# A change to a kernel

A Trainium2 kernel in raw Bass. Each change is traced through the code before it is run; then its result is given, and at the end why.

## The inputs

The reference program's inputs, by name, type and shape:

~~~text
x: float32 [1250, 1024]
src: int32 [21250]
dst: int32 [21250]
edge_type_8: int32 [21250]
L0_gnn_weight: float32 [8, 1024, 1024]
L0_gnn_root: float32 [1024, 1024]
L0_gnn_bias: float32 [1024]
L0_gnn_w_gate: float32 [2048, 1024]
L0_gnn_b_gate: float32 [1024]
L0_ffn_gate_w: float32 [8, 1024]
L0_ffn_w1: float32 [8, 1024, 256]
L0_ffn_w2: float32 [8, 256, 1024]
L0_ffn_w3: float32 [8, 1024, 256]
~~~

## The kernel

This version passes the check below. Parts that the changes do not touch are left out, as marked.

~~~python
import numpy as np
import concourse.bass as bass
from concourse import mybir
from contextlib import ExitStack
F32 = mybir.dt.float32
F32R = mybir.dt.float32r
BF16 = mybir.dt.bfloat16
I32 = mybir.dt.int32
U32 = mybir.dt.uint32
ALU = mybir.AluOpType
ACT = mybir.ActivationFunctionType
AX = mybir.AxisListType
P = 128
BANK = 512
# ... lines 15 to 35 left out
def build_program(nc, x, src, dst, edge_type, weight, root, bias, w_gate, b_gate,
                  gate_w, w1, w2, w3, out):
    s = shapes(x, src, weight, w1, gate_w)
    N, D, R, X, H, NT, NP, KC, HC = (s[k] for k in ("N", "D", "R", "X", "H", "NT", "NP", "KC", "HC"))
    E, EFULL, EREST, ECOLS, ET, MT, MTE = (
# ... lines 41 to 46 left out
    with ExitStack() as ctx:
        psum = [ctx.enter_context(nc.psum_tensor(f"bank{i}", [P, BANK], F32)) for i in range(8)]
        def sem(name):
            return ctx.enter_context(nc.semaphore(name))
# ... lines 51 to 54 left out
            def put(self, name, shape, dt):
                n = size[dt] * int(np.prod(shape[1:]))
                n = -(-n // 32) * 32
                assert self.at + n <= self.end, (name, self.at + n - self.end)
                t = nc.alloc_sbuf_tensor_at(name, shape, dt, offset=self.at)
                self.at += n
                return t
        KB = 1024
# ... lines 63 to 71 left out
        ident = keep.put("ident", [P, P], F32)
# ... lines 73 to 89 left out
        XN2 = dram("XN2", (NP, D))
# ... lines 91 to 113 left out
        before = z2t.put("before", [P, NT, ECOLS], F32)
# ... lines 115 to 165 left out
        YB, PLACE_BANK, COUNT_BANK = 4, psum[6], psum[7]
# ... lines 167 to 172 left out
        w_hi, w_lo = sem("w_hi_written"), sem("w_lo_written")
# ... lines 174 to 182 left out
        with nc.Block() as block:
            @block.sync
            def _(sp):
                def load(r, h, q, first=False):
                    n = r * 8 + h * 4 + q
                    if not first:
                        sp.wait_ge(w_lo, n - 1)
# ... lines 190 to 232 left out
            def _(act):
                def split_hi(r, h, q, first=False):
# ... lines 235 to 239 left out
                    nc.scalar.activation(whi[h][:, 2 * q:2 * q + 2, :], place, ACT.Copy).then_inc(w_hi, 1)
                def evacuate(r, h, j, first=False):
                    m = r * 2 * NT + h * NT + j
                    slot = (h * NT + j) % YB
                    act.wait_ge(y_ready, m + 1)
                    if not (first and h * NT + j < YB):
                        act.wait_ge(y_out[slot], 16 * (r * (2 * NT // YB) + (h * NT + j) // YB))
                    nc.scalar.activation(yout[:, slot], psum[slot][:], ACT.Copy).then_inc(y_evac, 1)
# ... lines 248 to 251 left out
                def x_hi(j):
                    for n in (2 * j, 2 * j + 1):
                        g = n % 2
                        act.wait_ge(tr_done, n + 1)
                        nc.scalar.activation(xhi[:, 4 * g:4 * g + 4, j * P:(j + 1) * P],
                                             psum[4 + n % 4][:].rearrange("p (k n) -> p k n", k=4),
                                             ACT.Copy).then_inc(hi_done, 1)
# ... lines 259 to 285 left out
            def _(dve):
                v = nc.vector
                def split_lo(r, h, q):
                    dve.wait_ge(w_hi, r * 8 + h * 4 + q + 1)
                    v.tensor_tensor(wlo[h][:, 2 * q:2 * q + 2, :], staged(r, h, q)[0],
                                    whi[h][:, 2 * q:2 * q + 2, :].bitcast(F32), ALU.subtract).then_inc(w_lo, 1)
# ... lines 292 to 365 left out
                def normalize(g):
# ... lines 367 to 381 left out
                    for j in range(a, b):
                        v.tensor_scalar(x_tile(j), x_tile(j), mean[:, j:j + 1], rstd[:, j:j + 1],
                                        ALU.subtract, ALU.mult).then_inc(norm_ready, 1)
                def x_lo(*tiles):
                    for n in (n for j in tiles for n in (2 * j, 2 * j + 1)):
# ... lines 387 to 389 left out
                        v.tensor_tensor(xlo[at], psum[4 + n % 4][:].rearrange("p (k n) -> p k n", k=4),
                                        xhi[at].bitcast(F32), ALU.subtract).then_inc(lo_done, 1)
# ... lines 392 to 443 left out
            def _(pool):
                built = sem("built")
                nc.gpsimd.memset(ident[:], 0.0).then_inc(built, 1)
# ... lines 447 to 467 left out
                for t in range(ET):
                    nc.gpsimd.indirect_dma_start(
                        out=edge_w[:, t:t + 1], out_offset=None, in_=INV,
                        in_offset=bass.IndirectOffsetOnAxis(ap=edge_key[:, t:t + 1], axis=0)).then_inc(w_gathered, 16)
                for j in range(NT):
                    pool.dma_start(acc[:, j * D:(j + 1) * D], bias.partition_broadcast(P)).then_inc(acc_set, 16)
# ... lines 474 to 476 left out
            def _(pe):
                def product(r, h, j, first=False):
                    m = r * 2 * NT + h * NT + j
                    slot = (h * NT + j) % YB
# ... lines 481 to 485 left out
                    for k in range(KC):
                        if j == 0 and k % 2 == 0:
                            pe.wait_ge(w_lo, r * 8 + h * 4 + k // 2 + 1)
# ... lines 489 to 543 left out
        GR, HR, SR = 5, 3, 4
# ... lines 545 to 550 left out
        w_hi, w_lo, w_free = sem("w3_hi_written"), sem("w3_lo_written"), sem("w3_half_used")
# ... lines 552 to 571 left out
        with nc.Block() as block:
            @block.sync
            def _(sp):
                def load(g, q):
                    n = 4 * (g - 1) + q
                    if n >= 2:
                        sp.wait_ge(w_lo, n - 1)
                    w = root if g < 2 else w_gate[D:2 * D, :]
                    sp.dma_start(stage[:, q % 2], w_rows(w, q, g % 2)).then_inc(w_in[q % 2], 16)
                for g in range(4):
                    for j in range(NT):
# ... lines 583 to 585 left out
                        if j == 2 and g == 3:
                            sp.wait_ge(w_lo, 12)
# ... lines 588 to 601 left out
            def _(pool):
                for t in range(ET + 1):
                    if t < ET:
                        if t >= GR:
                            pool.wait_ge(g_used, t - GR + 1)
                        nc.gpsimd.indirect_dma_start(
                            out=gath[:, t % GR], out_offset=None, in_=Y,
                            in_offset=bass.IndirectOffsetOnAxis(ap=edge_row[:, t:t + 1], axis=0)).then_inc(g_in[t % GR], 16)
# ... lines 610 to 615 left out
            def _(act):
                def split_hi(g, q):
# ... lines 618 to 622 left out
                    nc.scalar.activation(whi[0][:, 2 * q:2 * q + 2, :], stage[:, q % 2], ACT.Copy).then_inc(w_hi, 1)
                def edges_hi(t):
# ... lines 625 to 627 left out
                    nc.scalar.activation(ghi[:, t % HR], gath[:, t % GR], ACT.Copy,
                                         scale=edge_w[:, t:t + 1]).then_inc(g_hi, 1)
                def evacuate(g, j):
                    act.wait_ge(y_ready, g * NT + j + 1)
                    if g * NT + j >= 2:
                        act.wait_ge(y_out[j % 2], 16 * (g * (NT // 2) + j // 2))
                    nc.scalar.activation(yout[:, j % 2], psum[j % 2][:], ACT.Copy).then_inc(y_evac, 1)
# ... lines 635 to 642 left out
            def _(dve):
                v = nc.vector
                def split_lo(g, q):
                    dve.wait_ge(w_hi, 4 * (g - 1) + q + 1)
                    v.tensor_tensor(wlo[0][:, 2 * q:2 * q + 2, :], stage[:, q % 2],
                                    whi[0][:, 2 * q:2 * q + 2, :].bitcast(F32), ALU.subtract).then_inc(w_lo, 1)
                def edges_lo(t):
                    dve.wait_ge(g_hi, t + 1)
                    v.scalar_tensor_tensor(glo[:, t % GR], gath[:, t % GR], edge_w[:, t:t + 1],
                                           ghi[:, t % HR].bitcast(F32), ALU.mult, ALU.subtract).then_inc(g_lo, 1)
# ... lines 653 to 672 left out
            def _(pe):
                def product(g, j, k):
                    if k == 0 and g * NT + j >= 2:
                        pe.wait_ge(y_evac, g * NT + j - 1)
                    if g and j == 0 and k % 2 == 0:
                        pe.wait_ge(w_lo, 4 * (g - 1) + k // 2 + 1)
# ... lines 679 to 686 left out
                def edges(t):
# ... lines 688 to 693 left out
                    for c in range(2):
                        bank = psum[2 + 2 * (n % 3) + c]
                        cols = slice(c * BANK, (c + 1) * BANK)
# ... lines 697 to 736 left out
        w_hi, w_lo = sem("wg_hi_written"), sem("wg_lo_written")
# ... lines 738 to 746 left out
        with nc.Block() as block:
            @block.sync
            def _(sp):
# ... lines 750 to 759 left out
                def load(n):
                    if n >= 6:
                        sp.wait_ge(w_lo, n - 5)
# ... lines 763 to 767 left out
                sp.dma_start(gw_rows[0:X, :], gate_w).then_inc(small_in, 16)
# ... lines 769 to 776 left out
                for j in range(NT + 1):
# ... lines 778 to 789 left out
                    sp.dma_start(XN2[d * P:(d + 1) * P, :], xn2[:, d % 2]).then_inc(xn2_out[d % 2], 16)
# ... lines 791 to 794 left out
            def _(pool):
                pool.wait_ge(rows_in, 16)
                for j in range(NT):
# ... lines 798 to 800 left out
                    nc.gpsimd.tensor_tensor(th[:, i], th[:, i], xn[:, i], ALU.subtract).then_inc(diff_done, 1)
# ... lines 802 to 805 left out
            def _(act):
                def split_hi(n):
# ... lines 808 to 810 left out
                    nc.scalar.activation(wghi[:, 2 * q:2 * q + 2, h * HALF:(h + 1) * HALF], place,
                                         ACT.Copy).then_inc(w_hi, 1)
                def u_part(j):
                    for g in range(2):
# ... lines 815 to 817 left out
                        nc.scalar.activation(uhi[:, j % 2, g * BANK:(g + 1) * BANK], psum[g][:],
                                             ACT.Copy).then_inc(uhi_done, 1)
# ... lines 820 to 822 left out
                    nc.scalar.activation(th[:, j % 2], u[:, j % 2], ACT.Tanh).then_inc(th_done, 1)
                def xt_part(j):
                    for g in range(2):
# ... lines 826 to 828 left out
                        nc.scalar.activation(xn2t[:, 4 * g:4 * g + 4, :],
                                             psum[g][:].rearrange("p (k n) -> p k n", k=4),
                                             ACT.Copy).then_inc(tx_evac, 1)
# ... lines 832 to 837 left out
                nc.scalar.activation(gw_t[:], psum[7][:, 0:KC * X].rearrange("p (k e) -> p k e", e=X),
                                     ACT.Copy).then_inc(gwt_evac, 1)
# ... lines 840 to 847 left out
            def _(dve):
                v = nc.vector
                step = chain(dve)
                def split_lo(n):
                    h, q = n // 4, n % 4
                    dve.wait_ge(w_hi, n + 1)
                    at = (slice(None), slice(2 * q, 2 * q + 2), slice(h * HALF, (h + 1) * HALF))
                    v.tensor_tensor(wglo[at], wg_staged(n)[0], wghi[at].bitcast(F32), ALU.subtract).then_inc(w_lo, 1)
# ... lines 856 to 858 left out
                def u_low(j):
                    for g in range(2):
                        dve.wait_ge(uhi_done, 2 * j + g + 1)
                        at = (slice(None), j % 2, slice(g * BANK, (g + 1) * BANK))
                        v.tensor_tensor(ulo[at], psum[g][:], uhi[at].bitcast(F32), ALU.subtract).then_inc(ulo_done, 1)
                def x_norm(j):
                    i = j % 2
                    dve.wait_ge(x_in[i], 16 * (j // 2 + 1))
                    v.tensor_scalar(xn[:, i], xr[:, i], mean[:, j:j + 1], rstd[:, j:j + 1],
                                    ALU.subtract, ALU.mult).then_inc(xn_done, 1)
                def finish(j):
# ... lines 870 to 898 left out
                    v.tensor_scalar(xn2[:, i], x1[:, i], ag2[:, 0:1], rs[:, 3:4],
                                    ALU.subtract, ALU.mult).then_inc(xn2_done, 1)
# ... lines 901 to 920 left out
            def _(pe):
# ... lines 922 to 933 left out
                def turn_x(j, free):
                    turn(j, xn2, xn2_done, free, tx_done)
                def gate(j, c):
# ... lines 937 to 940 left out
                    for k in range(KC):
                        if j == 0 and k % 2 == 0:
                            pe.wait_ge(w_lo, 4 * c + k // 2 + 1)
                        at, cols = slice(k * P, (k + 1) * P), slice(c * BANK, (c + 1) * BANK)
# ... lines 945 to 949 left out
                def logits(j):
                    pe.wait_ge(tx_evac, 2 * (j + 1))
                    pe.wait_ge(gwt_evac, 1)
                    for k in range(KC):
                        ins = pe.matmul(LOGITS[:, j * X:(j + 1) * X], xn2t[:, k], gw_t[:, k],
                                        start=(k == 0), stop=(k == KC - 1))
# ... lines 956 to 958 left out
                for k in range(KC):
                    ins = pe.transpose(psum[7][:, k * X:(k + 1) * X], gw_rows[0:X, k * P:(k + 1) * P], ident[0:X, 0:X])
                ins.then_inc(gwt_done, 1)
                for j in range(NT):
# ... lines 963 to 965 left out
                    if j >= 2:
                        turn_x(j - 2, lambda g: [(ulo_done, 2 * min(j + 1, NT - 1) + g + 1)])
# ... lines 968 to 970 left out
                for j in (NT - 2, NT - 1):
                    turn_x(j, lambda g: [(tx_evac, 2 * (j - 1) + g + 1)])
                    logits(j)
        z5 = Zone(OFF_T, LIMIT - OFF_T)
        C2 = 2 * NT
        lg = z5.put("lg", [P, NT, X], F32)
        pr = z5.put("pr", [P, NT, X], F32)
# ... lines 978 to 982 left out
        oh_e = z5.put("oh_e", [P, X, C2], BF16)
        bef = z5.put("bef", [P, X, C2], F32)
        wit = z5.put("wit", [P, X, C2], F32)
        ce = z5.put("ce", [P, 4, X], F32)
        ce_i = z5.put("ce_i", [P, 2, X], I32)
        ones_e = z5.put("ones_e", [P, C2], F32)
        pos = z5.put("pos", [P, C2], F32)
        pos_i = z5.put("pos_i", [P, 3, C2], I32)
        p_lo = z5.put("p_lo", [P, C2], F32)
        p_hi = z5.put("p_hi", [P, C2], F32)
        tok_f = z5.put("tok_f", [P, NT], F32)
        poh_lo = z5.put("poh_lo", [P, C2, P], F32R)
        tok_s = z5.put("tok_s", [P, MTE], F32)
        tok_i = z5.put("tok_i", [P, MTE], I32)
# ... lines 997 to 1003 stand in the diff
        te = z5.put("te", [P, 2, MTE], F32)
        tile_expert = z5.put("tile_expert", [P, MTE], I32)
        tile_slot = z5.put("tile_slot", [P, MTE], I32)
        first_tile = z5.put("first_tile", [P, X], I32)
        rt_lg, rt_exp, rt_oh, rt_tot, rt_rank, rt_poh, rt_tok, rt_idx, rt_ready = (
            sem("shifted_logits_ready"), sem("exp_done"), sem("expert_onehot_ready"), sem("expert_totals_done"),
# ... lines 1010 to 1068 stand in the diff
                    at = slice(j * P, min(N, (j + 2) * P))
                    sp.dma_start(out[at, :], X1[at, :]).then_inc(out_stored, 16)
                sp.wait_ge(out_stored, 16 * (NT // 2))
            @block.gpsimd
            def _(pool):
                nc.gpsimd.iota(tok_f[:], pattern=[[P, NT]], base=1, channel_multiplier=1,
# ... lines 1075 to 1085 stand in the diff
                    if i >= 1:
                        pool.wait_ge(ye_out[(i - 1) % 2], 16 * ((i - 1) // 2 + 1))
# ... lines 1088 to 1199 stand in the diff
                step = chain(dve)
                def flat(t):
                    return t.rearrange("p a b -> p (a b)")
                step(v.tensor_reduce(red[:, 0, :], LOGITS[:, 0:NT * X].rearrange("p (j e) -> p j e", e=X), AX.X, ALU.max))
                v.tensor_tensor(lg[:], LOGITS[:, 0:NT * X].rearrange("p (j e) -> p j e", e=X),
                                red[:, 0, :].unsqueeze(2).to_broadcast([P, NT, X]), ALU.subtract).then_inc(rt_lg, 1)
                dve.wait_ge(rt_exp, 1)
                step(v.tensor_reduce(red[:, 1, :], pr[:], AX.X, ALU.add))
                step(v.reciprocal(red[:, 2, :], red[:, 1, :]))
                step(v.tensor_tensor(pr[:], pr[:], red[:, 2, :].unsqueeze(2).to_broadcast([P, NT, X]), ALU.mult))
                for j in range(NT):
                    ins = v.max(top[:, j, :], pr[:, j, :])
                step(ins)
# ... lines 1213 to 1216 left out
                step(v.tensor_scalar(past[:, 0:1], lanes[:], float(LASTP), float(X), ALU.is_ge, ALU.mult))
                step(v.tensor_scalar(sel_f[:, NT - 1, :], sel_f[:, NT - 1, :], past[:, 0:1], None, ALU.add))
                for e in range(X):
# ... lines 1220 to 1223 left out
                TOT = psum[4][:, 0:X * C2].rearrange("p (e c) -> p e c", e=X)
                for e in range(X):
                    ins = v.tensor_tensor_scan(bef[:, e, :], ones_e[:], TOT[:, e, :], 0.0, ALU.mult, ALU.add)
                step(ins)
                step(v.tensor_copy(ce[:, 0, :], bef[:, :, C2 - 1]))
                step(v.tensor_tensor(bef[:], bef[:], TOT, ALU.subtract))
# ... lines 1230 to 1232 left out
                step(v.tensor_tensor_scan(ce[:, 2, :], ones_e[:, 0:X], ce[:, 1, :], 0.0, ALU.mult, ALU.add))
                step(v.tensor_tensor(ce[:, 3, :], ce[:, 2, :], ce[:, 1, :], ALU.subtract))
                step(v.tensor_scalar(te[:, 0, :], iota[:, 0:MTE], float(P), None, ALU.mult))
                step(v.memset(te[:, 1, :], 0.0))
                for e in range(1, X):
                    step(v.scalar_tensor_tensor(te[:, 1, :], te[:, 0, :], ce[:, 3, e:e + 1], te[:, 1, :],
                                                ALU.is_ge, ALU.add))
                step(v.tensor_copy(tile_expert[:], te[:, 1, :]))
                step(v.tensor_scalar(tile_slot[:], tile_expert[:], 1, None, ALU.bitwise_and))
                v.tensor_scalar(first_tile[:], ce[:, 3, :], 1.0 / P, None, ALU.mult).then_inc(rt_ready, 1)
                dve.wait_ge(rt_rank, 1)
                step(v.tensor_tensor(wit[:], bef[:], psum[5][:, 0:X * C2].rearrange("p (e c) -> p e c", e=X), ALU.add))
                step(v.tensor_tensor(wit[:], wit[:], ce[:, 3, :].unsqueeze(2).to_broadcast([P, X, C2]), ALU.add))
                step(v.tensor_tensor(wit[:], wit[:], oh_e[:], ALU.mult))
                step(v.tensor_reduce(pos[:], wit[:].rearrange("p e c -> p c e"), AX.X, ALU.add))
                step(v.tensor_scalar(past[:, 1:2], past[:, 0:1], float(P * 256 // X), None, ALU.mult))
                step(v.tensor_scalar(pos[:, C2 - 2:C2], pos[:, C2 - 2:C2], past[:, 1:2], None, ALU.add))
# ... lines 1250 to 1257 left out
                v.tensor_tensor(sc[:, 1], top[:, :, 0:2], sc[:, 0].bitcast(F32), ALU.subtract)
                step(v.tensor_tensor(tile_hot[:], iota[:, 0:MTE].unsqueeze(1).to_broadcast([P, C2, MTE]),
                                     p_hi[:].unsqueeze(2).to_broadcast([P, C2, MTE]), ALU.is_equal))
                for n, val in enumerate((tok_c[:], sc[:, 0].bitcast(F32), sc[:, 1].bitcast(F32))):
                    v.tensor_tensor(place_val[:, :, n], tile_hot[:],
                                    flat(val).unsqueeze(2).to_broadcast([P, C2, MTE]), ALU.mult)
                for c in range(C2):
                    v.tensor_scalar(poh_lo[:, c], iota[:, 0:P], p_lo[:, c:c + 1], None,
                                    ALU.is_equal).then_inc(rt_poh, 1)
                dve.wait_ge(rt_tok, 1)
                step(v.tensor_scalar(tok_s[:], psum[7][:, 0:MTE], -1.0, 0.0, ALU.add, ALU.max))
                v.tensor_copy(tok_i[:], tok_s[:]).then_inc(rt_idx, 1)
                step(v.tensor_copy(score[:, 1], psum[7][:, 2 * MTE:3 * MTE]))
                step(v.tensor_scalar(lane_row[:], lanes[:], float(NP + 1), None, ALU.add))
                step(v.tensor_tensor(score[:, 0], psum[7][:, MTE:2 * MTE], score[:, 1], ALU.add))
# ... lines 1273 to 1341 stand in the diff
                pe.matmul(psum[4][:, 0:X * C2], ones[:], oh_e[:].rearrange("p e c -> p (e c)"),
                          start=True, stop=True).then_inc(rt_tot, 1)
                pe.matmul(psum[5][:, 0:X * C2], tri[:], oh_e[:].rearrange("p e c -> p (e c)"),
                          start=True, stop=True).then_inc(rt_rank, 1)
                for c in range(C2):
                    pe.wait_ge(rt_poh, c + 1)
# ... lines 1348 to 1414 stand in the diff
    import numpy as _np
    import concourse.bacc as _bacc
    from concourse import mybir as _mybir
    from concourse.bass_utils import run_bass_kernel_spmd as _run
    nc = _bacc.Bacc("TRN2", target_bir_lowering=False, num_devices=1)
    arrays, args = {}, []
    for name in _INS:
        a = _np.ascontiguousarray(inputs[name])
        arrays[f"in_{name}"] = a
        args.append(nc.dram_tensor(f"in_{name}", a.shape, _mybir.dt.from_np(a.dtype), kind="ExternalInput").ap())
    result = nc.dram_tensor("result", inputs["x"].shape, _mybir.dt.float32, kind="ExternalOutput").ap()
    build_program(nc, *args, result)
    r = _run(nc, [arrays], core_ids=[0])
    return r.results[0]["result"]
~~~

## The check

Each version is built for the chip and then run in the instruction-level simulator with its race detector on. The run must end, and the outputs must be finite and agree with the reference within bounds. A version can fail by a data race, a semaphore race, a deadlock, NaN or inf, wrong values, a read of memory that it has not written, or a refusal by the build. The simulator fills memory that was never written with NaN and refuses most reads of bytes that still belong to an earlier tile.

## Change 1, to the kernel above

~~~diff
--- before.py
+++ after.py
@@ -997,7 +997,6 @@
         tok_c = z5.put("tok_c", [P, NT, 2], F32)
         sc = z5.put("sc", [P, 2, NT, 2], F32R)
         score = z5.put("score", [P, 2, MTE], F32)
-        tile_score = z5.put("tile_score", [P, 2], F32)
         lane_row = z5.put("lane_row", [P, 1], F32)
         add_s = z5.put("add_s", [P, 2, MTE], F32)
         add_i = z5.put("add_i", [P, MTE], I32)
@@ -1010,59 +1009,55 @@
             sem("expert_ranks_done"), sem("token_onehots_ready"), sem("tokens_placed"), sem("token_index_ready"),
             sem("tile_expert_ready"))
         rt_iota = sem("token_numbers_ready")
-        w13_at = z5.at
-        w13hi = [z5.put(f"w13hi{i}", [P, KC, 2 * H], F32R) for i in range(2)]
-        w13lo = [z5.put(f"w13lo{i}", [P, KC, 2 * H], F32R) for i in range(2)]
-        w2hi = [z5.put(f"w2hi{i}", [P, HC, D], F32R) for i in range(2)]
-        w2lo = [z5.put(f"w2lo{i}", [P, HC, D], F32R) for i in range(2)]
-        raw_at = z5.at
-        raw13 = z5.put("raw13", [P, 2, KC, 2 * H], F32)
-        raw2 = z5.put("raw2", [P, 2, HC, D], F32)
-        xg = z5.put("xg", [P, 2, D], F32)
+        w13hi = z5.put("w13hi", [P, 2, KC, 2 * H], F32R)
+        w13lo = z5.put("w13lo", [P, 2, KC, 2 * H], F32R)
+        w2hi = z5.put("w2hi", [P, 2, HC, D], F32R)
+        w2lo = z5.put("w2lo", [P, 2, HC, D], F32R)
+        raw13 = z5.put("raw13", [P, KC, 2 * H], F32)
+        raw2 = z5.put("raw2", [P, HC, D], F32)
+        GX = 4
+        late_at = z5.at
+        xg = z5.put("xg", [P, GX, D], F32)
         xthi = z5.put("xthi", [P, 2, D], F32R)
         xtlo = z5.put("xtlo", [P, 2, D], F32R)
-        tile_hot = nc.alloc_sbuf_tensor_at("tile_hot", [P, C2, MTE], F32, offset=z5.at)
-        place_val = nc.alloc_sbuf_tensor_at("place_val", [P, C2, 3, MTE], F32R, offset=z5.at + 4 * C2 * MTE)
-        tanh_h = z5.put("tanh_h", [P, H], F32)
-        act_a = z5.put("act_a", [P, H], F32)
+        xraw = z5.put("xraw", [P, 2, D], F32)
+        tile_hot = nc.alloc_sbuf_tensor_at("tile_hot", [P, C2, MTE], F32, offset=late_at + 16 * KB)
+        place_val = nc.alloc_sbuf_tensor_at("place_val", [P, C2, 3, MTE], F32R,
+                                            offset=late_at + 16 * KB + 4 * C2 * MTE)
+        assert 16 * C2 * MTE <= 24 * KB
+        h_raw = z5.put("h_raw", [P, 2, 2 * H], F32)
+        gate_s = z5.put("gate_s", [P, 2, H], F32)
+        prod_s = z5.put("prod_s", [P, 2, H], F32)
         act_g = z5.put("act_g", [P, 2, H], F32)
         gthi = z5.put("gthi", [P, 2, H], F32R)
         gtlo = z5.put("gtlo", [P, 2, H], F32R)
+        gt_raw = z5.put("gt_raw", [P, H], F32)
         ye = z5.put("ye", [P, 2, D], F32)
-        raw_in = [sem(f"expert_loaded{i}") for i in range(2)]
-        experts_here, tiles_split = sem("experts_here"), sem("tiles_split")
-        ab_hi = [sem(f"w13_hi_written{c}") for c in range(2)]
-        ab_lo = [sem(f"w13_lo_written{c}") for c in range(2)]
-        c_hi, c_lo = sem("w2_hi_written"), sem("w2_lo_written")
-        xg_in = [sem(f"tokens_gathered{i}") for i in range(2)]
-        xt_done, xt_hi, xt_lo = sem("xt_done"), sem("xt_hi"), sem("xt_lo")
-        h_done, ht_done, a_done, g_done = sem("h_done"), sem("h_tanh_done"), sem("h_silu_done"), sem("g_done")
-        gt_done, gt_hi, gt_lo = sem("gt_done"), sem("gt_hi"), sem("gt_lo")
-        ye_done, ye_evac, ye_out = sem("ye_done"), [sem(f"ye_evacuated{i}") for i in range(2)], [
-            sem(f"ye_stored{i}") for i in range(2)]
-        assert (MT - 3) % 2 == 0 and HC == 2 and 2 * H == BANK
-        score_ready, score_here, out_stored = sem("scores_placed"), sem("tile_scores_here"), sem("out_stored")
+        raw13_in, raw2_in = sem("w13_loaded"), sem("w2_loaded")
+        w13_hi, w13_ready = sem("w13_hi_written"), [sem(f"w13_split{c}") for c in range(2)]
+        w2_hi, w2_ready = sem("w2_hi_written"), sem("w2_split")
+        hidden_done, out_done = sem("hidden_tiles_done"), sem("output_tiles_done")
+        xg_in = [sem(f"tokens_gathered{i}") for i in range(GX)]
+        xt_done, xt_hi, xt_raw, xt_lo = sem("xt_done"), sem("xt_hi"), sem("xt_read"), sem("xt_lo")
+        h_tanh, h_read, s_done, p_done, g_done = (
+            sem("h_tanh_done"), sem("h_read"), sem("h_sigmoid_done"), sem("h_product_done"), sem("g_done"))
+        gt_done, gt_hi, gt_read, gt_lo = sem("gt_done"), sem("gt_hi"), sem("gt_read"), sem("gt_lo")
+        ye_done, ye_evac = sem("ye_done"), [sem(f"ye_evacuated{i}") for i in range(2)]
+        ye_out = [sem(f"ye_stored{i}") for i in range(2)]
+        assert HC == 2 and 2 * H == BANK
+        score_ready, out_stored = sem("scores_placed"), sem("out_stored")
         with nc.Block() as block:
             @block.sync
             def _(sp):
-                sp.sem_inc(tiles_split, 1)
                 for e in range(X):
-                    i = e % 2
-                    if e == 2:
-                        sp.wait_ge(raw_in[0], 48)
-                        sp.sem_inc(experts_here, 1)
-                        sp.wait_ge(rt_ready, 1)
-                    if e >= 2:
-                        sp.wait_ge(raw_in[1 - i], 48 * ((e - 1) // 2 + 1))
-                        sp.sem_inc(experts_here, 1)
-                        used = sp.value_load(first_tile[0:1, e - 1:e], min_val=0, max_val=MT)
-                        sp.wait_ge(tiles_split, used + 1)
+                    if e >= 1:
+                        sp.wait_ge(w13_ready[1], e)
                     for n, w in enumerate((w1, w3)):
-                        sp.dma_start(raw13[:, i, :, n * H:(n + 1) * H],
-                                     w[e].rearrange("(k p) n -> p k n", p=P)).then_inc(raw_in[i], 16)
-                    sp.dma_start(raw2[:, i], w2[e].rearrange("(k p) n -> p k n", p=P)).then_inc(raw_in[i], 16)
-                sp.wait_ge(raw_in[(X - 1) % 2], 48 * ((X - 1) // 2 + 1))
-                sp.sem_inc(experts_here, 1)
+                        sp.dma_start(raw13[:, :, n * H:(n + 1) * H],
+                                     w[e].rearrange("(k p) n -> p k n", p=P)).then_inc(raw13_in, 16)
+                    if e >= 1:
+                        sp.wait_ge(w2_ready, e)
+                    sp.dma_start(raw2[:], w2[e].rearrange("(k p) n -> p k n", p=P)).then_inc(raw2_in, 16)
                 sp.wait_ge(ye_out[0], 16 * ((MT + 1) // 2))
                 sp.wait_ge(ye_out[1], 16 * (MT // 2))
                 for j in range(0, NT, 2):
@@ -1075,11 +1070,39 @@
                                allow_small_or_imprecise_dtypes=True).then_inc(rt_iota, 1)
                 pool.wait_ge(rt_idx, 1)
                 def gather(i):
+                    if i >= GX:
+                        pool.wait_ge(xt_done, 2 * (i - GX + 1))
+                    nc.gpsimd.indirect_dma_start(
+                        out=xg[:, i % GX], out_offset=None, in_=XN2,
+                        in_offset=bass.IndirectOffsetOnAxis(ap=tok_i[:, i:i + 1], axis=0)).then_inc(xg_in[i % GX], 16)
+                def lo_x(i):
+                    s = i % 2
                     if i >= 2:
-                        pool.wait_ge(xt_done, 2 * (i - 1))
-                    nc.gpsimd.indirect_dma_start(
-                        out=xg[:, i % 2], out_offset=None, in_=XN2,
-                        in_offset=bass.IndirectOffsetOnAxis(ap=tok_i[:, i:i + 1], axis=0)).then_inc(xg_in[i % 2], 16)
+                        pool.wait_ge(hidden_done, i)
+                    for g in range(2):
+                        at = slice(g * BANK, (g + 1) * BANK)
+                        pool.wait_ge(xt_hi, 2 * i + g + 1)
+                        pool.wait_ge(xt_raw, 2 * i + g + 1)
+                        nc.gpsimd.tensor_tensor(xtlo[:, s, at], xraw[:, s, at], xthi[:, s, at].bitcast(F32),
+                                                ALU.subtract).then_inc(xt_lo, 1)
+                def lo_g(i):
+                    s = i % 2
+                    pool.wait_ge(gt_hi, i + 1)
+                    pool.wait_ge(gt_read, i + 1)
+                    if i >= 2:
+                        pool.wait_ge(out_done, i)
+                    nc.gpsimd.tensor_tensor(gtlo[:, s], gt_raw[:], gthi[:, s].bitcast(F32),
+                                            ALU.subtract).then_inc(gt_lo, 1)
+                def silu(i):
+                    s = i % 2
+                    pool.wait_ge(h_read, i + 1)
+                    nc.gpsimd.tensor_tensor(prod_s[:, s], h_raw[:, s, 0:H], h_raw[:, s, H:2 * H],
+                                            ALU.mult).then_inc(p_done, 1)
+                    pool.wait_ge(p_done, i + 1)
+                    pool.wait_ge(s_done, i + 1)
+                    if i >= 2:
+                        pool.wait_ge(gt_done, i - 1)
+                    nc.gpsimd.tensor_tensor(act_g[:, s], prod_s[:, s], gate_s[:, s], ALU.mult).then_inc(g_done, 1)
                 def add_out(i):
                     for c in range(2):
                         pool.wait_ge(ye_evac[c], i + 1)
@@ -1088,112 +1111,76 @@
                     nc.gpsimd.indirect_dma_start(
                         out=X1, out_offset=bass.IndirectOffsetOnAxis(ap=add_i[:, i:i + 1], axis=0),
                         in_=ye[:, i % 2], in_offset=None, compute_op=ALU.add).then_inc(ye_out[i % 2], 16)
-                def put_score(i):
-                    nc.gpsimd.tensor_copy(tile_score[:, i % 2:i % 2 + 1], score[:, 0, i:i + 1]).then_inc(score_here, 1)
-                gather(0)
-                gather(1)
+                for i in range(GX):
+                    gather(i)
+                lo_x(0)
+                lo_x(1)
+                silu(0)
                 pool.wait_ge(score_ready, 1)
-                put_score(0)
-                put_score(1)
                 for i in range(MT):
-                    slot = pool.value_load(tile_slot[0:1, i:i + 1], min_val=0, max_val=1)
-                    pool.wait_ge(c_hi, i + 1)
-                    nc.gpsimd.tensor_tensor(w2lo[i % 2][:], raw2[:, bass.ds(slot, 1)].rearrange("p a k n -> p (a k) n"),
-                                            w2hi[i % 2][:].bitcast(F32), ALU.subtract).then_inc(c_lo, 1)
                     if i + 2 < MT:
-                        gather(i + 2)
-                    pool.wait_ge(c_lo, i + 1)
-                    for c in range(2):
-                        pool.wait_ge(ab_lo[c], i + 1)
-                    pool.sem_inc(tiles_split, 1)
+                        lo_x(i + 2)
+                    if i + GX < MT:
+                        gather(i + GX)
+                    lo_g(i)
                     if i >= 1:
                         add_out(i - 1)
-                        if i + 1 < MT:
-                            put_score(i + 1)
+                    if i + 1 < MT:
+                        silu(i + 1)
                 add_out(MT - 1)
             @block.scalar
             def _(act):
                 a = nc.scalar
                 act.wait_ge(rt_lg, 1)
                 a.activation(pr[:], lg[:], ACT.Exp).then_inc(rt_exp, 1)
-                def slot_of(i):
-                    return act.value_load(tile_slot[0:1, bass.ds(i, 1)], min_val=0, max_val=1)
-                def expert_of(i):
-                    return act.value_load(tile_expert[0:1, bass.ds(i, 1)], min_val=0, max_val=X - 1)
-                def hi_ab(i, s, c, slot, expert, first=False):
-                    if c == 0:
-                        act.wait_ge(experts_here, expert + 1)
-                        if not first:
-                            act.wait_ge(h_done, i - 1)
-                    a.activation(w13hi[s][:, 4 * c:4 * c + 4, :],
-                                 raw13[:, bass.ds(slot, 1), 4 * c:4 * c + 4, :].rearrange("p a k n -> p (a k) n"),
-                                 ACT.Copy).then_inc(ab_hi[c], 1)
-                def hi_c(i, s, slot, first=False):
-                    if not first:
-                        act.wait_ge(ye_done, 2 * (i - 1))
-                    a.activation(w2hi[s][:], raw2[:, bass.ds(slot, 1)].rearrange("p a k n -> p (a k) n"),
-                                 ACT.Copy).then_inc(c_hi, 1)
-                def hi_x(i, s, first=False):
+                def turned_x(i):
+                    s = i % 2
+                    if i >= 2:
+                        act.wait_ge(hidden_done, i)
+                        act.wait_ge(xt_lo, 2 * (i - 1))
                     for g in range(2):
+                        at = slice(g * BANK, (g + 1) * BANK)
                         act.wait_ge(xt_done, 2 * i + g + 1)
-                        if not first:
-                            act.wait_ge(h_done, i - 1)
-                        a.activation(xthi[:, s, g * BANK:(g + 1) * BANK], psum[2 + g][:], ACT.Copy).then_inc(xt_hi, 1)
-                def tanh(i, s, first=False):
-                    act.wait_ge(h_done, i + 1)
-                    if not first:
-                        act.wait_ge(a_done, i)
-                    a.activation(tanh_h[:], psum[s][:, 0:H], ACT.Tanh, scale=0.5).then_inc(ht_done, 1)
-                def hi_g(i, s, first=False):
+                        a.activation(xthi[:, s, at], psum[2 + g][:], ACT.Copy).then_inc(xt_hi, 1)
+                        a.activation(xraw[:, s, at], psum[2 + g][:], ACT.Copy).then_inc(xt_raw, 1)
+                def gate_h(i):
+                    s = i % 2
+                    act.wait_ge(hidden_done, i + 2)
+                    if i >= 2:
+                        act.wait_ge(g_done, i - 1)
+                    a.activation(gate_s[:, s], psum[s][:, 0:H], ACT.Tanh, scale=0.5).then_inc(h_tanh, 1)
+                    a.activation(h_raw[:, s], psum[s][:], ACT.Copy).then_inc(h_read, 1)
+                    act.wait_ge(h_tanh, i + 1)
+                    a.activation(gate_s[:, s], gate_s[:, s], ACT.Copy, bias=0.5, scale=0.5).then_inc(s_done, 1)
+                def turned_g(i):
+                    s = i % 2
                     act.wait_ge(gt_done, i + 1)
-                    if not first:
-                        act.wait_ge(ye_done, 2 * (i - 1))
+                    if i >= 2:
+                        act.wait_ge(out_done, i)
                     a.activation(gthi[:, s], psum[4][:, 0:H], ACT.Copy).then_inc(gt_hi, 1)
-                def evacuate(i, s, first=False):
-                    act.wait_ge(ye_done, 2 * i + 1)
-                    if not first:
-                        act.wait_ge(ye_out[s], 16 * ((i - s) // 2 if isinstance(i, int) else i_half[s]))
-                    act.wait_ge(score_here, i + 1)
-                    a.activation(ye[:, s, 0:BANK], psum[5][:], ACT.Copy,
-                                 scale=tile_score[:, s:s + 1]).then_inc(ye_evac[0], 1)
-                i_half = [0, 0]
-                act.wait_ge(rt_ready, 1)
-                slot, expert = slot_of(0), expert_of(0)
-                for c in range(2):
-                    hi_ab(0, 0, c, slot, expert, True)
-                hi_c(0, 0, slot, True)
-                slot, expert = slot_of(1), expert_of(1)
-                for c in range(2):
-                    hi_ab(1, 1, c, slot, expert, True)
-                hi_x(0, 0, True)
-                tanh(0, 0, True)
-                hi_x(1, 1, True)
-                def step5(i, s, two=True, one=True, n=None):
-                    if one:
-                        slot_c = slot_of(i + 1)
-                    if two:
-                        slot, expert = slot_of(i + 2), expert_of(i + 2)
-                    if n != 0:
-                        evacuate(i - 1, 1 - s, n in (1, 2))
-                    hi_g(i, s, n in (0, 1))
-                    if one:
-                        hi_c(i + 1, 1 - s, slot_c, n == 0)
-                    if two:
-                        hi_ab(i + 2, s, 0, slot, expert)
-                        hi_ab(i + 2, s, 1, slot, expert)
-                    if one:
-                        tanh(i + 1, 1 - s)
-                    if two:
-                        hi_x(i + 2, s)
-                for n in range(3):
-                    step5(n, n % 2, n=n)
-                with act.Fori(1, (MT - 3) // 2) as n:
-                    i_half[1], i_half[0] = n, n
-                    step5(2 * n + 1, 1)
-                    step5(2 * n + 2, 0)
-                step5(MT - 2, 1, two=False)
-                step5(MT - 1, 0, two=False, one=False)
-                evacuate(MT - 1, 0)
+                    if i >= 1:
+                        act.wait_ge(gt_lo, i)
+                    a.activation(gt_raw[:], psum[4][:, 0:H], ACT.Copy).then_inc(gt_read, 1)
+                def evacuate(i):
+                    s = i % 2
+                    for c in range(2):
+                        act.wait_ge(ye_done, 2 * i + c + 1)
+                        if i >= 2:
+                            act.wait_ge(ye_out[s], 16 * (i // 2))
+                        if i == 0 and c == 0:
+                            act.wait_ge(score_ready, 1)
+                        a.activation(ye[:, s, c * BANK:(c + 1) * BANK], psum[5 + c][:], ACT.Copy,
+                                     scale=score[:, 0, i:i + 1]).then_inc(ye_evac[c], 1)
+                turned_x(0)
+                turned_x(1)
+                gate_h(0)
+                for i in range(MT):
+                    if i + 2 < MT:
+                        turned_x(i + 2)
+                    turned_g(i)
+                    if i + 1 < MT:
+                        gate_h(i + 1)
+                    evacuate(i)
             @block.vector
             def _(dve):
                 v = nc.vector
@@ -1273,69 +1260,25 @@
                 step(v.tensor_scalar(add_s[:, 0], psum[7][:, 0:MTE], 0.5, lane_row[:], ALU.is_lt, ALU.mult))
                 step(v.scalar_tensor_tensor(add_s[:, 1], psum[7][:, 0:MTE], -1.0, add_s[:, 0], ALU.add, ALU.add))
                 v.tensor_copy(add_i[:], add_s[:, 1]).then_inc(score_ready, 1)
-                def slot_of(i):
-                    return dve.value_load(tile_slot[0:1, bass.ds(i, 1)], min_val=0, max_val=1)
-                def lo_ab(i, s, c, slot):
-                    dve.wait_ge(ab_hi[c], i + 1)
-                    v.tensor_tensor(w13lo[s][:, 4 * c:4 * c + 4, :],
-                                    raw13[:, bass.ds(slot, 1), 4 * c:4 * c + 4, :].rearrange("p a k n -> p (a k) n"),
-                                    w13hi[s][:, 4 * c:4 * c + 4, :].bitcast(F32), ALU.subtract).then_inc(ab_lo[c], 1)
-                def lo_x(i, s):
-                    for g in range(2):
-                        dve.wait_ge(xt_hi, 2 * i + g + 1)
-                        at = (slice(None), s, slice(g * BANK, (g + 1) * BANK))
-                        v.tensor_tensor(xtlo[at], psum[2 + g][:], xthi[at].bitcast(F32), ALU.subtract).then_inc(xt_lo, 1)
-                def silu(i, s, first=False):
-                    dve.wait_ge(ht_done, i + 1)
-                    v.scalar_tensor_tensor(act_a[:], tanh_h[:], 1.0, psum[s][:, 0:H], ALU.add, ALU.mult).then_inc(a_done, 1)
-                    dve.wait_ge(a_done, i + 1)
-                    if not first:
-                        dve.wait_ge(gt_done, i - 1)
-                    v.scalar_tensor_tensor(act_g[:, s], act_a[:], 0.5, psum[s][:, H:2 * H],
-                                           ALU.mult, ALU.mult).then_inc(g_done, 1)
-                def lo_g(i, s):
-                    dve.wait_ge(gt_hi, i + 1)
-                    v.tensor_tensor(gtlo[:, s], psum[4][:, 0:H], gthi[:, s].bitcast(F32), ALU.subtract).then_inc(gt_lo, 1)
-                dve.wait_ge(rt_ready, 1)
-                slot = slot_of(0)
-                for c in range(2):
-                    lo_ab(0, 0, c, slot)
-                lo_x(0, 0)
-                slot = slot_of(1)
-                for c in range(2):
-                    lo_ab(1, 1, c, slot)
-                silu(0, 0, True)
-                lo_x(1, 1)
-                i_half = [0, 0]
-                def evacuate(i, s, first=False):
-                    dve.wait_ge(ye_done, 2 * i + 2)
-                    if not first:
-                        dve.wait_ge(ye_out[s], 16 * ((i - s) // 2 if isinstance(i, int) else i_half[s]))
-                    dve.wait_ge(score_here, i + 1)
-                    v.tensor_scalar(ye[:, s, BANK:D], psum[6][:], tile_score[:, s:s + 1], None,
-                                    ALU.mult).then_inc(ye_evac[1], 1)
-                def step5(i, s, two=True, one=True, n=None):
-                    if two:
-                        slot = slot_of(i + 2)
-                    if n != 0:
-                        evacuate(i - 1, 1 - s, n in (1, 2))
-                    lo_g(i, s)
-                    if two:
-                        lo_ab(i + 2, s, 0, slot)
-                    if one:
-                        silu(i + 1, 1 - s, n == 0)
-                    if two:
-                        lo_x(i + 2, s)
-                        lo_ab(i + 2, s, 1, slot)
-                for n in range(3):
-                    step5(n, n % 2, n=n)
-                with dve.Fori(1, (MT - 3) // 2) as n:
-                    i_half[1], i_half[0] = n, n
-                    step5(2 * n + 1, 1)
-                    step5(2 * n + 2, 0)
-                step5(MT - 2, 1, two=False)
-                step5(MT - 1, 0, two=False, one=False)
-                evacuate(MT - 1, 0)
+                for e in range(X):
+                    s = e % 2
+                    tiles_before = None
+                    if e >= 2:
+                        tiles_before = dve.value_load(first_tile[0:1, e - 1:e], min_val=0, max_val=MT)
+                        dve.wait_ge(hidden_done, tiles_before + 1)
+                    dve.wait_ge(raw13_in, 32 * (e + 1))
+                    for c in range(2):
+                        at = slice(4 * c, 4 * c + 4)
+                        v.tensor_copy(w13hi[:, s, at], raw13[:, at]).then_inc(w13_hi, 1)
+                        dve.wait_ge(w13_hi, 2 * e + c + 1)
+                        v.tensor_tensor(w13lo[:, s, at], raw13[:, at], w13hi[:, s, at].bitcast(F32),
+                                        ALU.subtract).then_inc(w13_ready[c], 1)
+                    if e >= 2:
+                        dve.wait_ge(out_done, tiles_before + 1)
+                    dve.wait_ge(raw2_in, 16 * (e + 1))
+                    v.tensor_copy(w2hi[:, s], raw2[:]).then_inc(w2_hi, 1)
+                    dve.wait_ge(w2_hi, e + 1)
+                    v.tensor_tensor(w2lo[:, s], raw2[:], w2hi[:, s].bitcast(F32), ALU.subtract).then_inc(w2_ready, 1)
             @block.tensor
             def _(pe):
                 pe.wait_ge(rt_oh, 1)
@@ -1348,67 +1291,84 @@
                     ins = pe.matmul(psum[7][:, 0:3 * MTE], poh_lo[:, c], place_val[:, c].rearrange("p a t -> p (a t)"),
                                     start=(c == 0), stop=(c == C2 - 1))
                 ins.then_inc(rt_tok, 1)
-                def turn_x(i, s, first=False):
-                    pe.wait_ge(xg_in[s], 16 * (i // 2 + 1 if isinstance(i, int) else half_of[s] + 1))
+                def expert_of(i):
+                    return pe.value_load(tile_expert[0:1, i:i + 1], min_val=0, max_val=X - 1)
+                def slot_of(i):
+                    return pe.value_load(tile_slot[0:1, i:i + 1], min_val=0, max_val=1)
+                def turn_x(i):
+                    pe.wait_ge(xg_in[i % GX], 16 * (i // GX + 1))
                     for g in range(2):
-                        if not first:
-                            pe.wait_ge(xt_lo, 2 * (i - 1) + g + 1)
+                        if i >= 1:
+                            pe.wait_ge(xt_hi, 2 * (i - 1) + g + 1)
+                            pe.wait_ge(xt_raw, 2 * (i - 1) + g + 1)
                         for k in range(4):
                             c = 4 * g + k
-                            ins = pe.transpose(psum[2 + g][:, k * P:(k + 1) * P], xg[:, s, c * P:(c + 1) * P], ident[:])
+                            ins = pe.transpose(psum[2 + g][:, k * P:(k + 1) * P], xg[:, i % GX, c * P:(c + 1) * P],
+                                               ident[:])
                         ins.then_inc(xt_done, 1)
-                def hidden(i, s, c, first=False):
-                    pe.wait_ge(ab_lo[c], i + 1)
-                    pe.wait_ge(xt_lo, 2 * (i + 1))
-                    if not first:
-                        pe.wait_ge(g_done, i - 1)
+                def hidden(i, c, expert, slot):
+                    s = i % 2
+                    pe.wait_ge(w13_ready[c], expert + 1)
+                    if c == 0:
+                        pe.wait_ge(xt_lo, 2 * (i + 1))
+                        if i >= 2:
+                            pe.wait_ge(h_tanh, i - 1)
+                            pe.wait_ge(h_read, i - 1)
                     for k in range(4 * c, 4 * c + 4):
                         at = slice(k * P, (k + 1) * P)
-                        pe.matmul(psum[s][:], xthi[:, s, at], w13hi[s][:, k], start=(k == 0), stop=False)
-                        pe.matmul(psum[s][:], xthi[:, s, at], w13lo[s][:, k], start=False, stop=False)
-                        ins = pe.matmul(psum[s][:], xtlo[:, s, at], w13hi[s][:, k], start=False, stop=(k == KC - 1))
+                        w_hi = w13hi[:, bass.ds(slot, 1), k].rearrange("p a n -> p (a n)")
+                        w_lo = w13lo[:, bass.ds(slot, 1), k].rearrange("p a n -> p (a n)")
+                        pe.matmul(psum[s][:], xthi[:, s, at], w_hi, start=(k == 0), stop=False)
+                        pe.matmul(psum[s][:], xthi[:, s, at], w_lo, start=False, stop=False)
+                        ins = pe.matmul(psum[s][:], xtlo[:, s, at], w_hi, start=False, stop=(k == KC - 1))
                     if c == 1:
-                        ins.then_inc(h_done, 1)
-                def turn_g(i, s, first=False):
+                        ins.then_inc(hidden_done, 1)
+                def turn_g(i):
+                    s = i % 2
                     pe.wait_ge(g_done, i + 1)
-                    if not first:
-                        pe.wait_ge(gt_lo, i)
+                    if i >= 1:
+                        pe.wait_ge(gt_hi, i)
+                        pe.wait_ge(gt_read, i)
                     for k in range(HC):
                         ins = pe.transpose(psum[4][:, k * P:(k + 1) * P], act_g[:, s, k * P:(k + 1) * P], ident[:])
                     ins.then_inc(gt_done, 1)
-                def outputs(i, s, first=False):
-                    pe.wait_ge(c_lo, i + 1)
+                def outputs(i, expert, slot):
+                    s = i % 2
+                    pe.wait_ge(w2_ready, expert + 1)
                     pe.wait_ge(gt_lo, i + 1)
                     for c in range(2):
-                        if not first:
+                        if i >= 1:
                             pe.wait_ge(ye_evac[c], i)
+                        cols = slice(c * BANK, (c + 1) * BANK)
                         for k in range(HC):
-                            at, cols = slice(k * P, (k + 1) * P), slice(c * BANK, (c + 1) * BANK)
-                            pe.matmul(psum[5 + c][:], gthi[:, s, at], w2hi[s][:, k, cols], start=(k == 0), stop=False)
-                            pe.matmul(psum[5 + c][:], gthi[:, s, at], w2lo[s][:, k, cols], start=False, stop=False)
-                            ins = pe.matmul(psum[5 + c][:], gtlo[:, s, at], w2hi[s][:, k, cols], start=False,
-                                            stop=(k == HC - 1))
+                            at = slice(k * P, (k + 1) * P)
+                            w_hi = w2hi[:, bass.ds(slot, 1), k, cols].rearrange("p a n -> p (a n)")
+                            w_lo = w2lo[:, bass.ds(slot, 1), k, cols].rearrange("p a n -> p (a n)")
+                            pe.matmul(psum[5 + c][:], gthi[:, s, at], w_hi, start=(k == 0), stop=False)
+                            pe.matmul(psum[5 + c][:], gthi[:, s, at], w_lo, start=False, stop=False)
+                            ins = pe.matmul(psum[5 + c][:], gtlo[:, s, at], w_hi, start=False, stop=(k == HC - 1))
                         ins.then_inc(ye_done, 1)
-                half_of = [0, 0]
-                turn_x(0, 0, True)
-                hidden(0, 0, 0, True)
-                hidden(0, 0, 1, True)
-                turn_x(1, 1)
-                def step5(i, s, two=True, one=True, first=False):
-                    turn_g(i, s, first)
-                    if one:
-                        hidden(i + 1, 1 - s, 0, first)
-                        hidden(i + 1, 1 - s, 1, first)
-                    if two:
-                        turn_x(i + 2, s)
-                    outputs(i, s, first)
-                step5(0, 0, first=True)
-                with pe.Fori(0, (MT - 3) // 2) as n:
-                    half_of[1], half_of[0] = n + 1, n + 2
-                    step5(2 * n + 1, 1)
-                    step5(2 * n + 2, 0)
-                step5(MT - 2, 1, two=False)
-                step5(MT - 1, 0, two=False, one=False)
+                pe.sem_inc(hidden_done, 1)
+                pe.sem_inc(out_done, 1)
+                turn_x(0)
+                pe.wait_ge(rt_ready, 1)
+                expert, slot = expert_of(0), slot_of(0)
+                hidden(0, 0, expert, slot)
+                turn_x(1)
+                hidden(0, 1, expert, slot)
+                for i in range(MT):
+                    if i + 2 < MT:
+                        turn_x(i + 2)
+                    if i + 1 < MT:
+                        next_expert, next_slot = expert_of(i + 1), slot_of(i + 1)
+                        hidden(i + 1, 0, next_expert, next_slot)
+                    turn_g(i)
+                    if i + 1 < MT:
+                        hidden(i + 1, 1, next_expert, next_slot)
+                    outputs(i, expert, slot)
+                    pe.sem_inc(out_done, 1)
+                    if i + 1 < MT:
+                        expert, slot = next_expert, next_slot
 _INS = ["x", "src", "dst", "edge_type_8", "L0_gnn_weight", "L0_gnn_root", "L0_gnn_bias", "L0_gnn_w_gate",
         "L0_gnn_b_gate", "L0_ffn_gate_w", "L0_ffn_w1", "L0_ffn_w2", "L0_ffn_w3"]
 def kernel(**inputs):
~~~

### Trace

1. Hunks in order.
- `tile_score` is dropped.
- Expert buffers: `w13hi/lo` and `w2hi/lo` become single tensors with two slots. `raw13` and `raw2` become single. `xg` grows to 4 slots. `xraw`, `h_raw`, `gate_s`, `prod_s` and `gt_raw` are new, and `tile_hot`/`place_val` move to `late_at + 16 * KB`. The semaphore set is replaced.
- SP: loads wait on `w13_ready[1]` and `w2_ready`.
- Pool: gathers four deep, and takes over `lo_x`, `lo_g` and `silu`.
- ACT: unrolled; copies PSUM into `xraw`, `h_raw` and `gt_raw`, and evacuates banks 5 and 6.
- DVE: splits weights once per expert, paced by `hidden_done` and `out_done`.
- PE: unrolled, with weight slots read by register; `pe.sem_inc` on `hidden_done` and `out_done`.

2. Space. KC = 8, HC = 2, 2H = 512 and D = 1024 follow from the banks and slices. Old tail: 32+32+16+16+32+16+8+8+8+1+1+2+2+2+8 = 184 KiB. New tail: 32+32+16+16+16+8 = 120, then xg 16 and xthi, xtlo, xraw at 8 each make 160, then 4+2+2+2+2+2+1+8 = 23, giving 183 KiB. It shrinks, so `put` does not refuse it.

3. Does the aliased `tile_hot`/`place_val` survive until used? `xg` is the first 16 KiB after `late_at`, so the alias lies within xthi, xtlo and xraw (24 KiB, guarded by the assert). The last reader is the PE placing matmul before `ins.then_inc(rt_tok, 1)`. `xthi` is written after `act.wait_ge(xt_done, ...)`, whose transposes follow those matmuls on PE, and matmuls complete in program order. `xtlo` follows `xt_hi`. Ordered.

4. SP loads. At e=1, SP waits `w13_ready[1] >= 1`, so both subtracts of expert 0 are finished. Two DMAs give 32 counts, and DVE waits `raw13_in, 32 * (e + 1)`, the full total, while no later load can start. `raw2` waits `w2_ready >= e`. Both close.

5. DVE no longer waits for `rt_ready`. Is `first_tile` stable at its `value_load` for e=2? Many `step(...)` waits on later DVE instructions, and `rt_tok`, stand between. The ScalarE/VectorE queues are strict FIFO, so a finished later DVE instruction puts this write behind it. PE itself waits `rt_ready` before `expert_of(0)`.

6. PSUM banks. Banks 2 and 3: two ACT reads, and `turn_x(i)` waits `xt_hi` and `xt_raw` of i-1. Banks 0 and 1: `hidden(2)` waits `h_tanh >= 1` and `h_read >= 1`, the two ACT reads of tile 0. Bank 4: `turn_g` waits `gt_hi` and `gt_read`. Banks 5 and 6: `ye_evac[c] >= i`. Pool reads only the SBUF copies, which respects the rule that GpSimd has no PSUM access.

7. SBUF rings. `turned_x(2)` waits `hidden_done >= 2`: the initial 1 plus hidden(0). It also waits `xt_lo >= 2`, so `xthi` and `xraw` are free. `gather(4)` waits `xt_done >= 2`, freeing xg slot 0. `gate_h(2)` waits `g_done >= 1`, which follows `p_done`, so h_raw and gate_s slot 0 are free, and `prod_s` inherits this through `h_read`. `gt_raw` waits `gt_lo >= i`. `ye` waits `16 * (i // 2)`, the stores of i-2.

8. Arithmetic: the gate is 0.5*tanh(h/2)+0.5, multiplied by h1*h3, which equals silu(h1)*h3. An `ACT.Copy` with immediate scale and bias fits the affine that an ACTIVATE takes. Values hold.

9. Deadlock, first trip. PE: turn_x(0), hidden(0,0) after lo_x(0), turn_x(1), hidden(0,1), turn_x(2), hidden(1,0), turn_g(0). ACT reaches gate_h(0) after turned_x(1); Pool reaches silu(0). outputs(0) needs `gt_lo >= 1`, which Pool gives after lo_x(2), which needs turned_x(2), which needs only `hidden_done >= 2` and `xt_lo >= 2`. A middle trip repeats this shifted. At the last trip each `i + 1 < MT` guard falls away on all engines together.

10. Expert pacing. DVE at e waits for outputs of tile first_tile[e-1]-1, while PE issues hidden of the next tile first. That tile needs w13 of e-1, or of e if e-1 is empty, which DVE splits before the `out_done` wait. Only two consecutive empty experts would block it. That depends on routing data and is unlikely.

11. Does `out_done` mean that outputs finished? The lines are `outputs(i, expert, slot)` then `pe.sem_inc(out_done, 1)`. It rides on no matmul; the last matmul carries `ye_done`. The Trainium skill's PSUM page states that a sequencer instruction waits only for earlier instructions to be dispatched, so a trailing increment is not a completion signal. PE's queue is 64 deep, and no wait sits between the last matmul and the increment.

12. Who relies on it? For `gthi`, ACT first waits `gt_done >= i + 1`, and turn_g(i) follows outputs(i-2) on PE, so that use is covered by completion. `gtlo` follows `gt_hi` and is covered too.

13. DVE at e=2, s=0: `dve.wait_ge(out_done, tiles_before + 1)`, `raw2_in >= 48`, then `v.tensor_copy(w2hi[:, s], raw2[:])`. With first_tile[1] = 3 as a sample, the wait is for 4: the initial 1 plus the increments after outputs(0), (1) and (2). The fourth can land while outputs(2) is still reading `w2hi` slot 0 and `w2lo` slot 0. Does another wait cover those reads? The earlier `hidden_done >= 4` covers PE's work only through hidden(2), which PE issues before outputs(2). `raw2_in` depends on `w2_ready >= 2`, from DVE's own split of expert 1. Neither follows outputs(2), so the `w2hi` write is unordered with those matmuls. The same holds for every e from 2.

14. For contrast, `hidden_done` increments ride on the matmul itself after one initial `sem_inc`, so the w13 slots are properly guarded. In the old Pool code, `pool.sem_inc(tiles_split, 1)` came after explicit waits on `c_lo` and `ab_lo`; the new `out_done` has no such wait.

15. Weighing: layout, banks, counts and arithmetic close. The remaining fault is the overwrite of `w2hi`/`w2lo` under matmuls whose end is announced by a detached increment. It is missing order on every schedule, though a detector that treats the increment as following completion would let it through. The forecast is a data race on `w2hi`.

Verdict before the run: it fails with a data race (chance of passing: 36 in 100).

### Result

The version failed with a data race.

~~~text
RaceCondition: Single-core race (core 0)
WRITE(w2hi_15280) without proper synchronization with prior op READ(w2hi_15280) which is PE instruction #6879, but this WRITE is only synchronized with PE instructions through #6864.
Prior Instruction I-17748 :  PE Matmult out=[dt.float32@bank5_set:[[512, 128], [1, 512]]] in=[dt.float32r@w2hi_15280_set:R[PE_tmp_17742][[4096, 128], [1, 512]], dt.float32r@gtlo_15295_set:[[512, 128], [1, 128]]] start_tensor_calc=False stop_tensor_calc=False tile_size=(128, 128) tile_position=(0, 0) 
Current Instruction I-16946 : DVE TensorCopy wait:S[w2_loaded]>=48 out=[dt.float32r@w2hi_15280_set:[[4096, 128], [1, 2048]]] in=[dt.float32@raw2_15283_set:[[2048, 128], [1, 2048]]]  update:S[w2_hi_written]++1
~~~

## Trying a fix

Steps 11 and 13 found it: `w2_loaded` >= 48 is e = 2, its `w2hi` copy is I-16946, and the uncovered read is matmul #6879 on `bank5`; ordering stops at #6864. `out_done` must follow completion, so PE waits on `ye_done` first, keeping every count.

~~~diff
--- before.py
+++ after.py
@@ -1367,4 +1367,5 @@
                         hidden(i + 1, 1, next_expert, next_slot)
                     outputs(i, expert, slot)
+                    pe.wait_ge(ye_done, 2 * (i + 1))
                     pe.sem_inc(out_done, 1)
                     if i + 1 < MT:
~~~

After outputs(i), `ye_done` has 2 * (i + 1) increments, the last on the final matmul, so each later `out_done` increment covers all reads of `w2hi` and `w2lo`. The wait needs only PE's own issued work, so it adds no cycle, and no count or space changes. The remaining risk is a later hidden fault, above all the deadlock of step 10 with two consecutive empty experts, which depends on the routing. Chance of passing: 82 in 100.

The patched version passed the check.

The run confirms that the reported race is gone and that no other fault shows on this data; the patched version was not run on a chip. The patch cures the fault, since `out_done` now follows finished matmuls. It gives up PE's freedom to issue the next tile's transposes and matmuls before `outputs` completes. DVE's wait could instead count `ye_done` to `2 * tiles_before`; no run tested that.

## Why change 1 failed

The Trainium skill's PSUM page gives the deciding rule: a semaphore operation on the sequencer waits for earlier instructions to be dispatched, not to complete; an increment attached to the matmul fires on its completion. By the same page a chip could overwrite weights still being read.

In the original kernel `act.wait_ge(ye_done, 2 * (i - 1))`, counting increments carried by matmuls, guarded `w2hi`; `w2lo` followed through `c_hi`.

The trace in hindsight. The forecast of the trace was right, and by the right cause: steps 11 and 13 decided it.

Step 9 is false in "which needs only `hidden_done >= 2` and `xt_lo >= 2`": turned_x(2) also waits `xt_done` at 2*2+0+1 = 5 and then 6. PE's turn_x(2) supplies both earlier, so no cycle follows.

Step 5 rests partly on `chain(dve)`, whose definition is left out.

Step 10's block on two consecutive empty experts stands in the patched version unchanged; it also needs a tile before the pair and a tile of a later expert after it. The passing run did not meet it, and the routing data are not printed. The first result settles step 15's doubt: the detector does not take the detached increment as matmul completion.

To carry over. When a change frees a weight slot by a semaphore count, check that the increment which completes the count rides on the last matmul reading the slot or on a later one, or follows a wait for that matmul's completion, or rides on or follows an explicit drain on PE after that matmul, or that another wait of the writer covers those reads; a bare `sem_inc` after the matmuls on the PE queue does not show that they completed.
